# A change to a kernel

A Trainium2 kernel in raw Bass. Each change is traced through the code before it is run; then its result is given, and at the end why.

## The inputs

From the reference program:

~~~python
kernel_name = 'mk_adaln_d1_jaxref_r2_58bae6'
_drawn_inputs = setup_inputs
def setup_inputs(seed: int=0):
    np.random.seed(seed)
    _w = jnp.asarray
    def _L0_attn_setup():
        import jax, jax.numpy as jnp
        import numpy as np
        B, T, D, H = (4, 512, 512, 16)
        key = jax.random.key(seed)
        ks = jax.random.split(key, 7)
        x = jax.random.normal(ks[0], (B, T, D), dtype=jnp.float32)
        scale = 0.02
        Wq = jax.random.normal(ks[1], (D, D), dtype=jnp.float32) * scale
        Wk = jax.random.normal(ks[2], (D, D), dtype=jnp.float32) * scale
        Wv = jax.random.normal(ks[3], (D, D), dtype=jnp.float32) * scale
        bq = jax.random.normal(ks[4], (D,), dtype=jnp.float32) * scale
        bk = jax.random.normal(ks[5], (D,), dtype=jnp.float32) * scale
        bv = jax.random.normal(ks[6], (D,), dtype=jnp.float32) * scale
        temperature = jnp.ones((H, 1, 1), dtype=jnp.float32)
        return {'x': x, 'Wq': Wq, 'bq': bq, 'Wk': Wk, 'bk': bk, 'Wv': Wv, 'bv': bv, 'temperature': temperature}
    _L0_attn_in = _L0_attn_setup()
    def _L0_ffn_setup():
        import jax, jax.numpy as jnp
        import numpy as np
        CAPACITY_FACTOR = 0.5
        key = jax.random.key(seed)
        ks = jax.random.split(key, 5)
        B, S, D, F = (4, 2048, 512, 2048)
        scale_in = 1.0 / np.sqrt(D)
        scale_ff = 1.0 / np.sqrt(F)
        return {'hidden_states': jax.random.normal(ks[0], (B, S, D), dtype=jnp.float32), 'w_router': jax.random.normal(ks[1], (D,), dtype=jnp.float32) * scale_in, 'W1': jax.random.normal(ks[2], (D, F), dtype=jnp.float32) * scale_in, 'b1': jnp.zeros((F,), dtype=jnp.float32), 'W2': jax.random.normal(ks[3], (F, D), dtype=jnp.float32) * scale_ff, 'b2': jnp.zeros((D,), dtype=jnp.float32)}
    _L0_ffn_in = _L0_ffn_setup()
    _L0_c = _w((lambda *s: np.random.randn(*s).astype(np.float32) * 0.05)(8, 512))
    _L0_wmod = _w((lambda *s: np.random.randn(*s).astype(np.float32) * 0.05)(512, 6 * 512) * 512 ** (-0.5))
    _d = {'L0_attn_x': _L0_attn_in['x'], 'L0_attn_Wq': _L0_attn_in['Wq'], 'L0_attn_bq': _L0_attn_in['bq'], 'L0_attn_Wk': _L0_attn_in['Wk'], 'L0_attn_bk': _L0_attn_in['bk'], 'L0_attn_Wv': _L0_attn_in['Wv'], 'L0_attn_bv': _L0_attn_in['bv'], 'L0_attn_temperature': _L0_attn_in['temperature'], 'L0_ffn_w_router': _L0_ffn_in['w_router'], 'L0_ffn_W1': _L0_ffn_in['W1'], 'L0_ffn_b1': _L0_ffn_in['b1'], 'L0_ffn_W2': _L0_ffn_in['W2'], 'L0_ffn_b2': _L0_ffn_in['b2'], 'L0_c': _L0_c, 'L0_wmod': _L0_wmod}
    _x0 = _d['L0_attn_x']
    _d['L0_attn_x'] = jax.random.normal(jax.random.fold_in(jax.random.key(seed), 1), (8, 1024, 512), dtype=_x0.dtype)
    del _x0
    return _d
def setup_inputs(seed=0):
    import zlib
    import numpy as np
    out = dict(_drawn_inputs(seed))
    spreads = {'L0_attn_temperature': (1.0, 0.6), 'L0_ffn_b1': (0.0, 0.8), 'L0_ffn_b2': (0.0, 0.711)}
    factors = {'L0_attn_Wq': 6.634,
     'L0_attn_bq': 8.0,
     'L0_attn_Wk': 7.442,
     'L0_attn_bk': 8.0,
     'L0_attn_Wv': 7.631,
     'L0_attn_bv': 8.0}
    for name, (base, spread) in spreads.items():
        noise = np.random.default_rng([zlib.crc32(name.encode()), seed]).standard_normal(out[name].shape)
        drawn = base * np.exp(spread * noise) if base else spread * noise
        out[name] = jnp.asarray(drawn.astype(out[name].dtype))
    for name, factor in factors.items():
        out[name] = (out[name] * factor).astype(out[name].dtype)
    return out
~~~

## The kernel

This version passes the check below. Parts that the changes do not touch are left out, as marked.

~~~python
from contextlib import ExitStack
import concourse.bass as bass
from concourse import mybir
P = 128
B, T, D = 8, 1024, 512
H = 16
DH = D // H
F = 2048
KEEP = T // 2
CC = D // P
FC = F // P
HG = P // DH
TG = HG * DH * 2
GB = T // TG
NG = B * GB
NQ = T // P
WS = 64.0
QN_AFTER = 0
X1 = 3
NUM = 3
EPS = 1e-5
RING = 5
BIG = 1.0e6
GATE_MIN = 0.25
TB = T // P
PAD = (GB - 1) * 2 * P
ALU = mybir.AluOpType
ACT = mybir.ActivationFunctionType
AX = mybir.AxisListType
# ... lines 30 to 33 left out
class Ranks:
    def __init__(self, nc, ctx):
        def sb(name, shape, dt=F32):
            return ctx.enter_context(nc.sbuf_tensor(name, shape, dt))
        def sem(name):
            return ctx.enter_context(nc.semaphore(name))
# ... lines 40 to 60 left out
def count_above(nc, dve, r, t, count):
    if t >= 1:
        dve.wait_ge(r.s_cmp, count(2 * TB, 2 * t - 1))
    nc.vector.tensor_scalar(r.cmp_out[:, 0], r.srow[:], r.s8[:, t:t + 1], 0.0, ALU.is_gt, ALU.add,
                            accum_out=r.above[:, t:t + 1]).then_inc(r.s_cmp, 1)
    if t >= 1:
        dve.wait_ge(r.s_cmp, count(2 * TB, 2 * t))
    at = PAD - (t // 2) * 2 * P
    nc.vector.scalar_tensor_tensor(out=r.cmp_out[:, 1], in0=r.srow[:], scalar=r.s8[:, t:t + 1],
                                   in1=r.earlier[:, t % 2, at:at + TB * P], op0=ALU.is_equal, op1=ALU.mult,
                                   accum_out=r.ties[:, t:t + 1]).then_inc(r.s_cmp, 1)
def find_slots(nc, dve, r, tokens_b, count):
# ... lines 73 to 82 left out
def store_kept(nc, r, sel_rows):
    for t in range(TB):
        nc.gpsimd.indirect_dma_start(sel_rows, bass.IndirectOffsetOnAxis(r.slot[:, t:t + 1], 0), r.tok8[:, t, :], None,
                                     bounds_check=B * KEEP - 1, oob_is_err=False).then_inc(r.s_sel, 16)
def attention_phase(nc, x, w_qkv, b_qkv, temperature, w_router, c, w_mod, out, h_rows, mod_rows, sel_rows, score_rows, r):
# ... lines 88 to 93 left out
    with ExitStack() as ctx:
        def sb(name, shape, dt):
            return ctx.enter_context(nc.sbuf_tensor(name, shape, dt))
        def pb(name, shape):
            return ctx.enter_context(nc.psum_tensor(name, shape, F32))
        def sem(name):
            return ctx.enter_context(nc.semaphore(name))
# ... lines 101 to 129 left out
        qn = sb("qn", [P, 2, HG, DH], F32)
        probs = sb("probs", [P, 2, HG, T], F32)
        nmax = sb("nmax", [P, 2, HG], F32)
        rsum = sb("rsum", [P, 2, HG], F32)
        nhalf = sb("nhalf", [P, 2], F32)
        rhalf = sb("rhalf", [P, 2], F32)
        rinv = sb("rinv", [P, 2, HG], F32)
        x2 = sb("x2", [P, 2, D], F32)
        stats2 = sb("stats2", [P, 2, 6], F32)
        mv2 = sb("mv2", [P, 2, 2], F32)
        var2 = sb("var2", [P, 2], F32)
        nmean2 = sb("nmean2", [P, 2], F32)
        rstd2 = sb("rstd2", [P, 2], F32)
        hbuf = sb("hbuf", [P, 2, 2, D], F32)
        base = sb("base", [P, 2, 2, D], F32)
        dot_out = sb("dot_out", [P, 2, D], F32)
        c_sb = sb("c_sb", [B, D], F32)
        c_e = sb("c_e", [B, D], F32)
        cT = sb("cT", [P, CC, B], F32)
        mod_b = base[0:B].rearrange("b i p d -> b (i p) d")
        mod_t = sb("mod_t", [B, 2, D], F32)
        sign, size = hbuf[0:B, 0, 0], hbuf[0:B, 0, 1]
        acc = pb("acc", [P, 2 * D])
        sc = pb("sc", [P, RING, D])
        pj = pb("pj", [P, D])
        s_c = sem("s_c")
        s_in = sem("s_in")
        s_w = [sem(f"s_w{i}") for i in range(3)]
        s_wm = [sem(f"s_wm{i}") for i in range(6)]
        s_x = [sem(f"s_x{i}") for i in range(4)]
        s_rows = sem("s_rows")
        s_modst = sem("s_modst")
        s_stk = [[sem(f"s_stk{k}{i}") for i in range(2)] for k in range(2)]
        s_st = [sem(f"s_st{i}") for i in range(2)]
        s_id = sem("s_id")
        s_idle = sem("s_idle")
        s_const = sem("s_const")
        s_v = sem("s_v")
        s_wsplit = sem("s_wsplit")
        s_ce = sem("s_ce")
        s_silu = sem("s_silu")
        s_ct = sem("s_ct")
        s_ctc = sem("s_ctc")
        s_mod = sem("s_mod")
        s_modc = sem("s_modc")
        s_modv = sem("s_modv")
        s_mt = sem("s_mt")
        s_zero = sem("s_zero")
        s_sc = sem("s_sc")
        s_exps = sem("s_exps")
        s_tok = sem("s_tok")
        s_halves = sem("s_halves")
        s_sum = sem("s_sum")
        s_bias = sem("s_bias")
        s_table = sem("s_table")
        s_now = sem("s_now")
        s_bn1 = sem("s_bn1")
        s_var1 = sem("s_var1")
        s_r1 = sem("s_r1")
        s_xhat = sem("s_xhat")
        t_pe = sem("t_pe")
        t_evac = sem("t_evac")
        s_hi = sem("s_hi")
        s_ht = sem("s_ht")
        kv_pe = sem("kv_pe")
        kv_evac = sem("kv_evac")
        kv_hi = sem("kv_hi")
        kv_split = sem("kv_split")
        q_pe = sem("q_pe")
        q_evac = sem("q_evac")
        score_pe = sem("score_pe")
        max_done = sem("max_done")
        exp_done = sem("exp_done")
        inv_done = sem("inv_done")
        qn_done = sem("qn_done")
        pv_done = sem("pv_done")
        acc_free = sem("acc_free")
        x2_done = sem("x2_done")
        s_bn2 = sem("s_bn2")
        s_agg1 = sem("s_agg1")
        s_agg2 = sem("s_agg2")
        s_dot = sem("s_dot")
        s_var2 = sem("s_var2")
        s_r2 = sem("s_r2")
        s_xh2 = sem("s_xh2")
        s_hm = sem("s_hm")
        post_done = sem("post_done")
        block = ctx.enter_context(nc.Block())
        wm_stage = [probs[:, j // 2, 2 * (j % 2):2 * (j % 2) + 2, :].rearrange("p a (b n) -> p (a b) n", n=D) for j in range(4)]
        wm_stage += [stacks[1][:, j].bitcast(F32).rearrange("p a n -> p (a n)").rearrange("p (c n) -> p c n", c=CC) for j in range(2)]
        w_stage = [stacks[0][:, j].bitcast(F32).rearrange("p a n -> p (a n)").rearrange("p (c n) -> p c n", c=CC) for j in range(2)]
        w_stage += [hbuf[:].rearrange("p a b n -> p (a b) n")]
        bias_stage = dot_out
        MOD_ORDER = (1, 0, 2, 3, 4, 5)
        UNITS = GB * NQ * HG
        def banks(u):
            return 2 * (u % UNITS) % RING, (2 * (u % UNITS) + 1) % RING
        def wraps(u):
            return banks(u)[1] == 0
        def wrapped(u):
            return sum(wraps(k) for k in range(u))
        def scores_at(u):
            a, z = banks(u)
            return sc[:, a:z + 1, :].rearrange("p a n -> p (a n)")
        def last_user(u, bank):
            return next(d for d in range(1, 4) if bank in banks(u - d))
        WRAPS = wrapped(UNITS)
        @block.sync
        def _(sp):
            for i in range(2):
                sp.sem_inc(s_st[i], 16)
            sp.dma_start(c_sb[:], c).then_inc(s_c, 16)
            sp.dma_start(xt[0][:], x_g[0]).then_inc(s_x[0], 16)
            def stage_mod(j):
                m = MOD_ORDER[j]
                sp.dma_start(wm_stage[j], w_mod[:, m * D:(m + 1) * D].rearrange("(c p) n -> p c n", p=P)).then_inc(s_wm[j], 16)
            stage_mod(0)
            stage_mod(1)
            for k, w in enumerate((Wk, Wv)):
                sp.dma_start(w_stage[k], w.rearrange("(c p) n -> p c n", p=P)).then_inc(s_w[k], 16)
            for k, b_kv in enumerate((bk, bv)):
                for row in (0, DH):
                    sp.dma_start(bias_stage[row:row + 1, k, :], b_kv.partition_broadcast(1)).then_inc(s_in, 16)
            sp.dma_start(router_row[:], w_router.partition_broadcast(P)).then_inc(s_in, 16)
            with nc.allow_non_contiguous_dma(reason="512 biases and 16 temperatures, once"):
                sp.dma_start(bq_col[:], bq.rearrange("(c p) -> p c", p=P)).then_inc(s_in, 16)
                t_hq = temperature.rearrange("(g q) a b -> q (g a b)", q=HG)
                for hq in range(HG):
                    sp.dma_start(temp_col[DH * hq:DH * (hq + 1), :], t_hq[hq].partition_broadcast(DH)).then_inc(s_in, 16)
            stage_mod(2)
            sp.dma_start(w_stage[2], Wq.rearrange("(c p) n -> p c n", p=P)).then_inc(s_w[2], 16)
            sp.dma_start(xt[1][:], x_g[1]).then_inc(s_x[1], 16)
            for j in range(3, 6):
                stage_mod(j)
            sp.dma_start(xt[2][:], x_g[2]).then_inc(s_x[2], 16)
            def replicate(m_par, k, split_count):
                src, parts = ((k16, (0, 0, 1, 1)), (v16, (0, 1, 0, 1)))[k]
                sp.wait_ge(kv_split, split_count)
                for hq in range(HG):
                    for blk in range(P // DH):
                        sp.dma_start(stacks[m_par][DH * blk:DH * (blk + 1), k, hq, :],
                                     src[DH * hq:DH * (hq + 1), parts[blk], :]).then_inc(s_stk[k][m_par], 16)
            def store_rows(n, par):
                sp.dma_start(h_g[n], hbuf[:, par]).then_inc(s_st[par], 16)
                sp.dma_start(out_g[n], base[:, par]).then_inc(s_st[par], 16)
            sp.wait_ge(s_wsplit, 6)
            replicate(0, 0, 2)
            replicate(0, 1, 4)
            sp.wait_ge(s_modv, 1)
            sp.dma_start(mod_rows, mod_b).then_inc(s_modst, 16)
            sp.wait_ge(s_modst, 16)
            with sp.Fori(0, B) as b:
                ahead = [sp.snap(b * GB + g + 3 if g + 3 < GB else ((b + 1) % B) * GB + (g + 3) % GB) for g in range(GB)]
                before = [sp.snap(b * GB + g - 1 if g >= 1 else ((b + B - 1) % B) * GB + GB - 1) for g in range(GB)]
                for g in range(GB):
                    sp.wait_ge(x2_done, b * GB + g + 1)
                    sp.dma_start(xt[(g + 3) % 4][:], x_g[ahead[g]]).then_inc(s_x[(g + 3) % 4], 16)
                    sp.wait_ge(pv_done, b * GB * NQ + g * NQ + 1)
                    sp.sem_inc(s_idle, 1)
                    replicate((g + 1) % 2, 0, b * GB * 4 + 4 * (g + 1) + 2)
                    replicate((g + 1) % 2, 1, b * GB * 4 + 4 * (g + 1) + 4)
                    sp.wait_ge(post_done, b * GB + g + 1)
                    store_rows(before[g], (g + 1) % 2)
                    if g == 0:
                        for j in range(4):
                            sp.dma_start(rows[:, j, :], mod_rows[b, j].partition_broadcast(P)).then_inc(s_rows, 16)
            def store_scores(bs):
                with nc.allow_non_contiguous_dma(reason="4 byte scores, a few thousand in all"):
                    for k in bs:
                        at = 2 + k * TB
                        sp.dma_start(score_rows[k].rearrange("(t p) -> p t", p=P), scores[:, at:at + TB]).then_inc(s_sc, 16)
            store_scores(range(B - 1))
            sp.wait_ge(s_sc, 16 * (B - 1))
            sp.dma_start(r.srow[:], score_rows[0].partition_broadcast(P)).then_inc(r.s_srow, 16)
            sp.wait_ge(s_dot, 2 * NG + 2)
            store_scores([B - 1])
            sp.wait_ge(post_done, NG + 1)
            store_rows(NG - 1, (NG - 1) % 2)
            sp.wait_ge(s_sc, 16 * B)
            for i in range(2):
                sp.wait_ge(s_st[i], 32 * (NG // 2 + i) + 16)
                for k in range(2):
                    sp.wait_ge(s_stk[k][i], 256 * (NG // 2 + 1 - i))
            for i in range(4):
                sp.wait_ge(s_x[i], 16 * (NG // 4 + (i < 3)))
        def stk_count(b, g_next):
            return b * (256 * GB // 2) + 256 * (g_next // 2 + 1)
        @block.tensor
        def _(pe):
            def scores_of(quad_g, i, hq, unit, u):
                par = quad_g % 2
                for half, bank in enumerate(banks(u)):
                    ago = last_user(u, bank)
                    if u >= 0 or unit + 2 > ago:
                        pe.wait_ge(exp_done, unit + 2 - ago)
                    mm = nc.tensor.matmul(sc[:, bank, :],
                                          stacks[par][:, 0, hq, i * P:(i + 1) * P],
                                          stacks[par][:, 1, hq, half * D:(half + 1) * D], start=True, stop=True)
                mm.then_inc(score_pe, 1)
            def kv_slice(par, kk):
                w, p = (wk16, wv16)[kk // 2], kk % 2
                nc.tensor.matmul(pj[:], ones16[:], bias16[:, kk // 2, :], start=True, stop=False)
# ... lines 332 to 349 left out
            def t_slice(s):
                for ci in range(2):
                    for p in range(2):
                        mm = nc.tensor.transpose(pj[:, ci * 2 * P + p * P:ci * 2 * P + (p + 1) * P],
                                                 xhat[:, p, (2 * s + ci) * P:(2 * s + ci + 1) * P], ident[:])
                mm.then_inc(t_pe, 1)
            def whole(piece):
                for _ in piece:
                    pass
            def pv_half(g, i, half):
                for hq in range(HG):
                    mm = nc.tensor.matmul(acc[DH * hq:DH * (hq + 1), half * D:(half + 1) * D],
                                          qn[:, i % 2, hq, :], probs[:, i % 2, hq, half * D:(half + 1) * D],
                                          start=(i == 0), stop=(i == NQ - 1))
                if half == 1:
                    mm.then_inc(pv_done, 1)
# ... lines 366 to 373 left out
            def modulate(j):
                pe.wait_ge(s_wm[j], 16)
                for cc in range(CC):
                    mm = nc.tensor.matmul(mod_banks[j % 4], cT[:, cc, :], wm_stage[j][:, cc, :], start=(cc == 0), stop=(cc == CC - 1))
                mm.then_inc(s_mod, 1)
# ... lines 379 to 415 left out
            with pe.Fori(0, B) as b:
                for g in range(GB):
                    n4 = b * (GB * 4) + 4 * (g + 1)
                    n2 = b * (GB * 2) + 2 * (g + 1)
                    for i in range(NQ):
# ... lines 421 to 423 left out
                        bank_free = ((q_evac, n2), (kv_evac, n4 + 1), (kv_evac, n4 + 2), (kv_evac, n4 + 3),
                                     (kv_evac, n4 + 4), (t_evac, n2 + 3), (t_evac, n2 + 4), (q_evac, n2 + 1))[i]
                        qg, qi = (g, i + 1) if i + 1 < NQ else (g + 1, 0)
                        u = (g * NQ + i) * HG
                        unit = b * UNITS + u + HG
                        if qi == 0:
                            for k in range(2):
# ... lines 431 to 437 left out
                        if piece is None:
                            t_slice(i - 4)
                        else:
                            next(piece)
                        scores_of(qg, qi, 1, unit + 1, u + 1)
                        if piece is not None:
# ... lines 444 to 452 left out
        def _(act):
# ... lines 454 to 457 left out
            def evac_kv(g, kk, count, free):
                act.wait_ge(kv_pe, count)
                if free is not None:
                    act.wait_ge(kv_split, free)
                nc.scalar.activation(kv32[kk % 2][:], pj[:], ACT.Identity,
                                     scale=tempw_col[:, g:g + 1] if kk < 2 else 1.0 / WS).then_inc(kv_evac, 1)
            def evac_t(s, count):
                act.wait_ge(t_pe, count)
                for ci in range(2):
                    cc = 2 * s + ci
                    a = nc.scalar.activation(hT32[:, cc, :], pj[:, ci * 2 * P:(ci + 1) * 2 * P], ACT.Identity,
                                             bias=mod_now[:, CC + cc:CC + cc + 1], scale=mod_now[:, cc:cc + 1])
                a.then_inc(t_evac, 1)
            def evac_q(par, s, count):
                act.wait_ge(q_pe, count)
                for ci in range(2):
                    cc = 2 * s + ci
                    a = nc.scalar.activation(qT[par][:, cc, :], pj[:, ci * 2 * P:(ci + 1) * 2 * P], ACT.Identity,
                                             bias=bq_col[:, cc:cc + 1], scale=1.0 / WS)
                a.then_inc(q_evac, 1)
            def exp_unit(par, hq, count, u):
                act.wait_ge(max_done, count)
                if wraps(u):
                    for half, (bank, total) in enumerate(zip(banks(u), (rsum[:, par, hq:hq + 1], rhalf[:, par:par + 1]))):
                        a = nc.scalar.activation(probs[:, par, hq, half * D:(half + 1) * D], sc[:, bank, :], ACT.Exp,
                                                 bias=nmax[:, par, hq:hq + 1], accum_out=total)
                else:
                    a = nc.scalar.activation(probs[:, par, hq, :], scores_at(u), ACT.Exp,
                                             bias=nmax[:, par, hq:hq + 1], accum_out=rsum[:, par, hq:hq + 1])
                a.then_inc(exp_done, 1)
# ... lines 488 to 492 left out
            for kk in range(4):
                evac_kv(0, kk, kk + 1, kk - 1 if kk >= 2 else None)
            act.wait_ge(s_ht, 1)
            evac_t(0, 3)
            evac_t(1, 4)
            evac_q(0, 0, 1)
            evac_q(0, 1, 2)
            for hq in range(HG):
                exp_unit(0, hq, hq + 1, hq - HG)
            with act.Fori(0, B) as b:
                for g in range(GB):
                    n4 = b * (GB * 4) + 4 * (g + 1)
                    n2 = b * (GB * 2) + 2 * (g + 1)
                    for i in range(NQ):
                        act.wait_ge(pv_done, b * (GB * NQ) + g * NQ + i + 1)
                        u = (g * NQ + i) * HG
                        for hq in range(HG):
                            exp_unit((i + 1) % 2, hq, b * UNITS + u + HG + hq + 1, u + hq)
                            if hq != (0 if i in (4, 5) else 1):
                                continue
                            if i < 4:
                                evac_kv((g + 1) % GB, i, n4 + i + 1, n4 + i - 1)
                            elif i < 6:
                                if i == 4 and g == 2:
                                    act.wait_ge(t_evac, n2 + 2)
                                    nc.scalar.activation(mod_now[:], mod_table[:, b + 1, :], ACT.Identity).then_inc(s_now, 1)
                                if i == 4:
                                    act.wait_ge(s_ht, b * GB + g + 2)
                                    act.wait_ge(s_now, b + 1 + (g >= 2))
                                evac_t(i - 4, n2 + i - 1)
                            else:
                                evac_q((g + 1) % 2, i - 6, n2 + i - 5)
            act.wait_ge(s_dot, 2 * NG)
            nc.scalar.activation(r.e_neg[:, 0:(B - 1) * TB], scores[:, 2:2 + (B - 1) * TB], ACT.Exp, scale=-1.0).then_inc(s_exps, 1)
            act.wait_ge(s_dot, 2 * NG + 2)
            nc.scalar.activation(r.e_neg[:, (B - 1) * TB:], scores[:, 2 + (B - 1) * TB:], ACT.Exp, scale=-1.0).then_inc(s_exps, 1)
        @block.vector
        def _(dve):
            nc.vector.memset(acc[:], 0.0)
            nc.vector.memset(warm[:], 0.0).then_inc(s_const, 1)
            nc.vector.memset(minus_half[:], -0.5).then_inc(s_const, 1)
            dve.wait_ge(s_ce, 1)
            nc.vector.tensor_scalar(mod_t[:, 0, :], c_e[:], 1.0, None, ALU.add).then_inc(s_v, 1)
            dve.wait_ge(s_v, 1)
            nc.vector.reciprocal(mod_t[:, 1, :], mod_t[:, 0, :]).then_inc(s_v, 1)
            dve.wait_ge(s_v, 2)
            nc.vector.tensor_tensor(c_e[:], c_sb[:], mod_t[:, 1, :], ALU.mult).then_inc(s_silu, 1)
            dve.wait_ge(s_ct, 1)
            nc.vector.tensor_copy(cT[:], pj[:, 0:CC * B].rearrange("p (c b) -> p c b", b=B)).then_inc(s_ctc, 1)
            def wait_alone(s, count):
                dve.wait_ge(s, count)
                dve.sem_inc(s_idle, 1)
            def stats_of_x(buf, p, loads):
                dve.wait_ge(s_x[buf], loads)
                nc.vector.bn_stats(stats1[:, p, :], xt[buf][:, p, :]).then_inc(s_bn1, 1)
            def aggregate(count):
                wait_alone(s_bn1, count * 2)
                for p in range(2):
                    st = nc.vector.bn_aggr(mv1[:, p, :], stats1[:, p, :])
                st.then_inc(s_agg1, 1)
                dve.wait_ge(s_agg1, count)
                nc.vector.tensor_scalar(var1[:], mv1[:, :, 1], EPS, None, ALU.add)
                nc.vector.tensor_scalar(nmean1[:], mv1[:, :, 0], -1.0, None, ALU.mult).then_inc(s_var1, 1)
            for p in range(2):
                stats_of_x(0, p, 16)
            aggregate(1)
            mod_banks = [sc[0:B, j, :] for j in range(4)]
            dve.wait_ge(s_mod, 1)
            nc.vector.tensor_scalar(mod_t[:, 0, :], mod_banks[0], 1.0, None, ALU.add)
            dve.wait_ge(s_mod, 2)
            nc.vector.tensor_copy(mod_t[:, 1, :], mod_banks[1]).then_inc(s_mt, 1)
            dve.wait_ge(s_ct, 2)
            tab = sc[:, 4, 0:2 * CC * B].rearrange("p (k b) -> p b k", b=B)
            nc.vector.tensor_copy(mod_table[:, B, :], tab[:, B - 1, :])
            nc.vector.tensor_copy(mod_now[:], tab[:, 0, :]).then_inc(s_now, 1)
            nc.vector.tensor_copy(mod_table[:, 0:B, :], tab).then_inc(s_table, 1)
            for k, (w16, st) in enumerate(zip((wk16, wv16, wq16), w_stage)):
                dve.wait_ge(s_w[k], 16)
                nc.vector.tensor_scalar(w16[:, 0], st, WS, None, ALU.mult).then_inc(s_wsplit, 1)
                dve.wait_ge(s_wsplit, 2 * k + 1)
                nc.vector.scalar_tensor_tensor(out=w16[:, 1], in0=st, scalar=WS, in1=w16[:, 0],
                                               op0=ALU.mult, op1=ALU.subtract).then_inc(s_wsplit, 1)
                if k == 0:
                    dve.wait_ge(s_in, 10 * 16)
                    nc.vector.tensor_scalar(tempw_col[:], temp_col[:], 1.0 / WS, None, ALU.mult).then_inc(s_bias, 1)
                    dve.wait_ge(s_bias, 2)
                    lo_row = slice(DH, DH + 1)
                    nc.vector.tensor_scalar(bias16[0:1], bias_stage[0:1], WS, None, ALU.mult)
                    nc.vector.tensor_scalar(bias16[lo_row], bias_stage[lo_row], WS, None, ALU.mult).then_inc(s_v, 1)
                    dve.wait_ge(s_v, 3)
                    nc.vector.scalar_tensor_tensor(out=bias16[lo_row], in0=bias_stage[lo_row], scalar=WS, in1=bias16[lo_row],
                                                   op0=ALU.mult, op1=ALU.subtract).then_inc(s_bias, 1)
            def row_max(par, hq, count, b, u):
                dve.wait_ge(score_pe, count)
                dst = nmax[:, par, hq:hq + 1]
                if wraps(u):
                    for half, bank in enumerate(banks(u)):
                        r = nc.vector.tensor_reduce(nhalf[:, half:half + 1], sc[:, bank, :], AX.X, ALU.max, negate=True)
                    r.then_inc(s_halves, 1)
                    dve.wait_ge(s_halves, 1 if u < 0 else b * WRAPS + (wrapped(u) + 2))
                    nc.vector.tensor_tensor(dst, nhalf[:, 0:1], nhalf[:, 1:2], ALU.min).then_inc(max_done, 1)
                else:
                    nc.vector.tensor_reduce(dst, scores_at(u), AX.X, ALU.max, negate=True).then_inc(max_done, 1)
            dve.wait_ge(s_xhat, 1)
            for p in range(2):
                stats_of_x(1, p, 16)
            aggregate(2)
            for k, (row, add) in enumerate(((0, 0.0), (2, 0.0), (1, 1.0), (3, 0.0))):
                dve.wait_ge(s_mod, k + 3)
                last = nc.vector.tensor_scalar(mod_b[:, row, :], mod_banks[(k + 2) % 4], add, None, ALU.add)
            last.then_inc(s_modc, 1)
            dve.wait_ge(s_modc, 1)
            v = 3
            for row in (0, 3):
                gate = mod_b[:, row, :]
                nc.vector.tensor_scalar(sign, gate, 0.0, 2.0, ALU.is_ge, ALU.mult).then_inc(s_v, 1)
                nc.vector.scalar_tensor_tensor(out=size, in0=gate, scalar=-1.0, in1=gate, op0=ALU.mult, op1=ALU.max).then_inc(s_v, 1)
                dve.wait_ge(s_v, v + 2)
                nc.vector.tensor_scalar(sign, sign, -1.0, None, ALU.add).then_inc(s_v, 1)
                dve.wait_ge(s_v, v + 3)
                nc.vector.scalar_tensor_tensor(out=gate, in0=size, scalar=GATE_MIN, in1=sign,
                                               op0=ALU.max, op1=ALU.mult).then_inc(s_v, 1)
                dve.wait_ge(s_v, v + 4)
                v += 4
            nc.vector.tensor_copy(size, sign).then_inc(s_modv, 1)
            for hq in range(HG):
                row_max(0, hq, hq + 1, 0, hq - HG)
            def dot_router(p, b, g):
                nc.vector.scalar_tensor_tensor(out=dot_out[:, p], in0=hbuf[:, (g + 1) % 2, p, :], scalar=1.0, in1=router_row[:],
                                               op0=ALU.mult, op1=ALU.mult,
                                               accum_out=scores[:, bass.ds(b * (2 * GB) + 2 * g + p, 1)]).then_inc(s_dot, 1)
            def gated(b, g):
                dve.wait_ge(pv_done, b * (GB * NQ) + g * NQ + 1)
                if g == 1:
                    dve.wait_ge(s_rows, b * 64 + 64)
                nc.vector.tensor_tensor(x2[:], acc[:].rearrange("q (p n) -> q p n", p=2),
                                        rows[:, 0:1, :].broadcast_to([P, 2, D]), ALU.mult).then_inc(acc_free, 1)
            def stats_of_x2(b, g, p):
                dve.wait_ge(x2_done, b * GB + g + 1)
                nc.vector.bn_stats(stats2[:, p, :], x2[:, p, :]).then_inc(s_bn2, 1)
            def aggregate2(b, g):
                wait_alone(s_bn2, b * (2 * GB) + 2 * (g + 1))
                for p in range(2):
                    st = nc.vector.bn_aggr(mv2[:, p, :], stats2[:, p, :])
                st.then_inc(s_agg2, 1)
                dve.wait_ge(s_agg2, b * GB + g + 1)
                nc.vector.tensor_scalar(var2[:], mv2[:, :, 1], EPS, None, ALU.add)
                nc.vector.tensor_scalar(nmean2[:], mv2[:, :, 0], -1.0, None, ALU.mult).then_inc(s_var2, 1)
            def whole_sum(par, hq, b, u):
                dve.wait_ge(exp_done, b * UNITS + u + HG + 2)
                total = rsum[:, par, hq:hq + 1]
                nc.vector.tensor_tensor(total, total, rhalf[:, par:par + 1], ALU.add).then_inc(s_sum, 1)
            def q_over_sums(b, g, i):
                u = (g * NQ + i) * HG
                for hq in range(2, HG):
                    if wraps(u - HG + hq):
                        whole_sum(i % 2, hq, b, u - HG + hq)
                dve.wait_ge(exp_done, b * UNITS + u + HG + 1)
                if any(wraps(u - HG + hq) for hq in range(HG)):
                    dve.wait_ge(s_sum, b * WRAPS + (wrapped(u) + 1))
                nc.vector.reciprocal(rinv[:, i % 2, :], rsum[:, i % 2, :]).then_inc(inv_done, 1)
                if i == 0:
                    dve.wait_ge(q_evac, b * (2 * GB) + 2 * (g + 1))
                dve.wait_ge(inv_done, b * (GB * NQ) + g * NQ + i + 1)
                nc.vector.tensor_tensor(
                    qn[:, i % 2], qT[g % 2][:, i % CC, (i // CC) * P:(i // CC + 1) * P].rearrange("p (h j) -> p h j", j=DH),
                    rinv[:, i % 2, :].unsqueeze(2).broadcast_to([P, HG, DH]), ALU.mult).then_inc(qn_done, 1)
            dve.wait_ge(s_xhat, 2)
            for p in range(2):
                stats_of_x(2, p, 16)
            aggregate(3)
            with dve.Fori(0, B) as b:
                for g in range(GB):
                    for i in range(NQ):
                        par = (i + 1) % 2
                        u = (g * NQ + i) * HG
                        unit = b * UNITS + u + HG
                        for hq in range(HG):
                            row_max(par, hq, unit + hq + 1, b, u + hq)
                            if hq >= 2 and wraps(u + hq - 2):
                                whole_sum(par, hq - 2, b, u + hq - 2)
                            if hq == 0 and i == 0:
                                gated(b, g)
                            if hq == QN_AFTER:
                                q_over_sums(b, g, i)
                            if hq == 1 and 1 <= i <= 2:
                                stats_of_x2(b, g, i - 1)
                            if hq == 2 and i == 2:
                                aggregate2(b, g)
                            if hq == 1 and X1 <= i <= X1 + 1:
                                if i == X1:
                                    dve.wait_ge(s_xhat, b * GB + g + 3)
                                stats_of_x((g + 3) % 4, i - X1, b * 16 + 16 * ((g + 3) // 4 + 1))
                            if hq == 2 and i == X1 + 1:
                                aggregate(b * GB + g + 4)
                            if hq == 1 and i >= 6:
                                dve.wait_ge(post_done, b * GB + g + 1)
                                dot_router(i - 6, b, g)
            gated(B, 0)
            for p in range(2):
                stats_of_x2(B, 0, p)
            aggregate2(B, 0)
            def weights(part, count):
                dve.wait_ge(s_exps, count)
                nc.vector.tensor_scalar(r.e_neg[:, part], r.e_neg[:, part], 1.0, None, ALU.add).then_inc(s_tok, 1)
                dve.wait_ge(s_tok, 2 * count)
                nc.vector.reciprocal(r.tokens[:, part, 1], r.e_neg[:, part]).then_inc(s_tok, 1)
            dve.wait_ge(r.s_const, 2)
            nc.vector.tensor_copy(r.tokens[:, :, 0], r.tok_i[:]).then_inc(s_tok, 1)
            nc.vector.memset(r.first[:], 0.0)
            nc.vector.tensor_copy(r.s8[:], scores[:, 2:2 + TB])
            weights(slice(0, (B - 1) * TB), 1)
            dve.wait_ge(s_tok, 3)
            dve.wait_ge(r.s_srow, 16)
            for t in range(TB):
                count_above(nc, dve, r, t, lambda per, off: off)
            find_slots(nc, dve, r, r.tokens[:, 0:TB, :], lambda per, off: off)
            dve.wait_ge(post_done, NG + 1)
            for p in range(2):
                dot_router(p, B, 0)
            weights(slice((B - 1) * TB, B * TB), 2)
        @block.gpsimd
        def _(pool):
            nc.gpsimd.memset(ident[:], 0.0).then_inc(s_id, 1)
            pool.wait_ge(s_id, 1)
            nc.gpsimd.affine_select(out=ident[:], in_=ident[:], compare_op=ALU.not_equal, fill=1.0, base=0,
                                    pattern=[[-1, P]], channel_multiplier=1).then_inc(s_id, 1)
            pool.wait_ge(s_const, 2)
            nc.gpsimd.memset(ones16[:], 1.0)
            nc.gpsimd.memset(bias16[:], 0.0).then_inc(s_bias, 1)
            nc.gpsimd.iota(r.tok_i[:], pattern=[[2 * P, NG], [1, 2]], base=0, channel_multiplier=2)
            for p in range(2):
                nc.gpsimd.memset(r.earlier[:, p, 0:PAD + 2 * P], 1.0)
                last = nc.gpsimd.memset(r.earlier[:, p, PAD + 2 * P:], 0.0)
            last.then_inc(r.s_const, 1)
            pool.wait_ge(r.s_const, 1)
            for p in range(2):
                for pp in range(2):
                    part = r.earlier[:, p, PAD + pp * P:PAD + (pp + 1) * P]
                    last = nc.gpsimd.affine_select(out=part, in_=part, compare_op=ALU.is_ge if p > pp else ALU.is_gt, fill=0.0,
                                                   base=0, pattern=[[-1, P]], channel_multiplier=1)
            last.then_inc(r.s_const, 1)
            nc.gpsimd.memset(rows[:], 0.0)
            nc.gpsimd.memset(xt[3][:], 0.0).then_inc(s_zero, 1)
            def wait_alone(s, count):
                pool.wait_ge(s, count)
                pool.sem_inc(s_idle, 1)
            def normed(dst, src, var, nmean, rstd, s_var, s_r, s_out, count):
                pool.wait_ge(s_var, count)
                nc.gpsimd.tensor_tensor(rstd[:], var[:], minus_half[:], ALU.pow).then_inc(s_r, 1)
                wait_alone(s_r, count)
                for p in range(2):
                    last = nc.gpsimd.tensor_scalar(dst[:, p, :], src[:, p, :], nmean[:, p:p + 1], rstd[:, p:p + 1], ALU.add, ALU.mult)
                last.then_inc(s_out, 1)
            def split_hT(par, count, t_count):
                wait_alone(t_evac, t_count)
                nc.gpsimd.tensor_scalar(hT16[par][:, 0], hT32[:], 1.0, None, ALU.mult).then_inc(s_hi, 1)
                pool.wait_ge(s_hi, count)
                nc.gpsimd.tensor_tensor(hT16[par][:, 1], hT32[:], hT16[par][:, 0], ALU.subtract).then_inc(s_ht, 1)
            def split_kv(kk, count):
                dst = (k16, v16)[kk // 2][:, :, (kk % 2) * D:(kk % 2 + 1) * D]
                wait_alone(kv_evac, count)
                nc.gpsimd.tensor_scalar(dst[:, 0], kv32[kk % 2][:], 1.0, None, ALU.mult).then_inc(kv_hi, 1)
                pool.wait_ge(kv_hi, count)
                nc.gpsimd.tensor_tensor(dst[:, 1], kv32[kk % 2][:], dst[:, 0], ALU.subtract).then_inc(kv_split, 1)
# ... lines 758 to 765 left out
            def residual(b, g):
                pool.wait_ge(acc_free, b * GB + g + 1)
                nc.gpsimd.tensor_tensor(x2[:], x2[:], xt[(g + 3) % 4][:], ALU.add).then_inc(x2_done, 1)
            def normed_before(b, g):
                par = (g + 1) % 2
                pool.wait_ge(s_st[par], b * (32 * GB // 2) + 32 * (g // 2) + 16)
                normed(hbuf[:, par], x2, var2, nmean2, rstd2, s_var2, s_r2, s_xh2, b * GB + g + 1)
            def times_row(dst, a, row, op, done):
                nc.gpsimd.tensor_tensor(dst, a, rows[:, row:row + 1, :].broadcast_to([P, 2, D]), op).then_inc(s_hm, 1)
                pool.wait_ge(s_hm, done)
            def h_of_before(b, g):
                h = hbuf[:, (g + 1) % 2]
                pool.wait_ge(s_xh2, b * GB + g + 1)
                times_row(h, h, 1, ALU.mult, b * (3 * GB) + 3 * g + 1)
                times_row(h, h, 2, ALU.add, b * (3 * GB) + 3 * g + 2)
            def base_of_before(b, g):
                par = (g + 1) % 2
                times_row(base[:, par], hbuf[:, par], 3, ALU.mult, b * (3 * GB) + 3 * g + 3)
                nc.gpsimd.tensor_tensor(base[:, par], base[:, par], x2[:], ALU.add).then_inc(post_done, 1)
# ... lines 785 to 804 left out
def ffn_phase(nc, W1, b1, W2, b2, out, h_rows, sel_rows, mod_rows, score_rows, r):
    out_rows = out.rearrange("b t d -> (b t) d")
    sel_b = sel_rows.rearrange("(b k s) w -> b s k w", b=B, s=P)
    KT = KEEP // P
    with ExitStack() as ctx:
        def sb(name, shape, dt):
            return ctx.enter_context(nc.sbuf_tensor(name, shape, dt))
        def pb(name, shape):
            return ctx.enter_context(nc.psum_tensor(name, shape, F32))
        def sem(name):
            return ctx.enter_context(nc.semaphore(name))
# ... lines 816 to 861 left out
        def batches(eng, body):
            with eng.Fori(0, B // 2 - 1) as bb:
                for par in range(2):
                    body(bb, par, False, False)
            for par in range(2):
                body(B // 2 - 1, par, par == 1, True)
        def n_of(bb, par, per, off):
            return bb * (2 * per) + (per * par + off)
        @block.sync
        def _(sp):
            def load_kept(bb, par):
                with nc.allow_non_contiguous_dma(reason="number and weight of 512 tokens"):
                    sp.wait_ge(r.s_sel, n_of(bb, par, 16 * TB, 16 * TB))
                    sp.dma_start(kept[:, par], sel_b[bb * 2 + par]).then_inc(s_kept[par], 16)
            def load_scores(bat):
                sp.dma_start(r.srow[:], score_rows[bat].partition_broadcast(P)).then_inc(r.s_srow, 16)
            for j in range(8):
                if j == 5:
                    load_kept(0, 0)
                    load_scores(1)
                if j < 4:
                    src = W1[:, j * D:(j + 1) * D].rearrange("(c p) n -> p c n", p=P)
                else:
                    src = W2[(j - 4) * 4 * P:(j - 3) * 4 * P, :].rearrange("(k p) n -> p k n", p=P)
                    sp.wait_ge(w_lo, j - 3)
                sp.dma_start(stage[:, j % 4], src).then_inc(s_stage[j], 16)
                if j == 3:
                    sp.dma_start(b2_row[:], b2.partition_broadcast(P)).then_inc(s_b, 16)
                    with nc.allow_non_contiguous_dma(reason="2048 biases, once"):
                        sp.dma_start(b1_col[:], b1.rearrange("(f p) -> p f", p=P)).then_inc(s_b, 16)
            def body(bb, par, last, peeled):
                sp.wait_ge(y_done, n_of(bb, par, KT, 0) + 1)
                sp.dma_start(gb_row[:, par], mod_rows[bb * 2 + par, 3].partition_broadcast(P)).then_inc(s_gb[par], 16)
                if not last:
                    load_kept(bb + (par == 1), 1 - par)
                if not peeled:
                    load_scores(bb * 2 + par + 2)
            batches(sp, body)
            for i in range(2):
                sp.wait_ge(s_out[i], 16 * KT * B // 2)
        @block.tensor
        def _(pe):
            def transpose_kept(bb, par, cc):
                if cc == 0:
                    pe.wait_ge(s_gh[par], bb * (16 * KT) + 16 * KT)
                if cc >= 2:
                    pe.wait_ge(ft_lo, n_of(bb, par, CC, cc - 1))
                for kt in range(KT):
                    mm = nc.tensor.transpose(aux[cc % 2][:, kt * P:(kt + 1) * P], hs[:, par, kt, cc * P:(cc + 1) * P], id2[:])
                mm.then_inc(ft_pe, 1)
            def ff1(bb, par, f):
                pe.wait_ge(gelu_done, n_of(bb, par, FC, f + 1))
                if f % 4 == 0:
                    pe.wait_ge(w_lo, f // 4 + 1)
                terms = [(cc, a, z) for cc in range(CC) for z, a in ((0, 0), (0, 1), (1, 0))]
                for t, (cc, a, z) in enumerate(terms):
                    mm = nc.tensor.matmul(ff[f % 2][:], w1_16[:, z, cc, f * P:(f + 1) * P], fT16[:, par, a, cc, :],
                                          start=(t == 0), stop=(t == len(terms) - 1))
                mm.then_inc(ff1_pe, 1)
            def ff2(bb, par, f):
                if f % 4 == 0:
                    pe.wait_ge(w_lo, 4 + f // 4 + 1)
                if f == 0:
                    pe.wait_ge(acc_out, n_of(bb, par, KT, 0) + 1)
                pe.wait_ge(g_split, n_of(bb, par, FC, f + 3))
                for kt in range(KT):
                    for t, (a, z) in enumerate(((0, 0), (0, 1), (1, 0))):
                        mm = nc.tensor.matmul(acc[kt][:], g16[:, f % 2, a, kt * P:(kt + 1) * P], w2_16[:, z, f, :],
                                              start=(f == 0 and t == 0), stop=(f == FC - 1 and t == 2))
                mm.then_inc(ff2_pe, 1)
            pe.wait_ge(s_c2, 2)
            for cc in range(CC):
                transpose_kept(0, 0, cc)
            def body(bb, par, last, peeled):
                pe.wait_ge(ft_lo, n_of(bb, par, CC, CC))
                for f in range(FC):
                    ff1(bb, par, f)
                    if f >= 1:
                        ff2(bb, par, f - 1)
                    if not last and f >= FC - CC:
                        transpose_kept(bb + (par == 1), 1 - par, f - (FC - CC))
                ff2(bb, par, FC - 1)
            batches(pe, body)
        @block.scalar
        def _(act):
            def high_part(j):
                act.wait_ge(s_stage[j], 16)
                if j < 4:
                    dst = w1_16[:, 0, :, j * D:(j + 1) * D]
                else:
                    dst = w2_16[:, 0, 4 * (j - 4):4 * (j - 3), :]
                nc.scalar.activation(dst, stage[:, j % 4], ACT.Identity, scale=WS).then_inc(w_hi, 1)
            def kept_high(bb, par, cc):
                act.wait_ge(ft_pe, n_of(bb, par, CC, cc + 1))
                nc.scalar.activation(fT16[:, par, 0, cc, :], aux[cc % 2][:], ACT.Identity).then_inc(ft_hi, 1)
            act.wait_ge(s_d, 1)
            nc.scalar.activation(warm2[:], warm2[:], ACT.Gelu_apprx_tanh).then_inc(gelu_done, 2)
            for j in range(8):
                high_part(j)
            for cc in range(CC):
                kept_high(0, 0, cc)
            act.wait_ge(s_b, 32)
            def body(bb, par, last, peeled):
                for f in range(FC):
                    act.wait_ge(g_split, n_of(bb, par, FC, f + 1))
                    act.wait_ge(ff1_pe, n_of(bb, par, FC, f + 1))
                    nc.scalar.activation(g32[:, f % 2, :], ff[f % 2][:], ACT.Gelu_apprx_tanh, bias=b1_col[:, f:f + 1],
                                         scale=1.0 / WS).then_inc(gelu_done, 1)
                    if not last and f > FC - CC:
                        kept_high(bb + (par == 1), 1 - par, f - (FC - CC) - 1)
                if not last:
                    kept_high(bb + (par == 1), 1 - par, CC - 1)
            batches(act, body)
        @block.vector
        def _(dve):
# ... lines 977 to 980 left out
            def low_part(j):
                dve.wait_ge(w_hi, j + 1)
                if j < 4:
                    hi, lo = (w1_16[:, z, :, j * D:(j + 1) * D] for z in range(2))
                else:
                    hi, lo = (w2_16[:, z, 4 * (j - 4):4 * (j - 3), :] for z in range(2))
                nc.vector.scalar_tensor_tensor(out=lo, in0=stage[:, j % 4], scalar=WS, in1=hi, op0=ALU.mult,
                                               op1=ALU.subtract).then_inc(w_lo, 1)
            def numbers(bb, par):
                dve.wait_ge(s_kept[par], bb * 16 + 16)
                nc.vector.tensor_copy(kept_i[:, par], kept[:, par, :, 0]).then_inc(s_ids, 1)
            def kept_low(bb, par, cc):
                dve.wait_ge(ft_hi, n_of(bb, par, CC, cc + 1))
                nc.vector.tensor_tensor(fT16[:, par, 1, cc, :], aux[cc % 2][:], fT16[:, par, 0, cc, :], ALU.subtract).then_inc(ft_lo, 1)
# ... lines 995 to 1000 left out
            def body(bb, par, last, peeled):
# ... lines 1002 to 1029 left out
                if not last:
                    return
                for kt in range(KT):
                    if kt == 0:
# ... lines 1034 to 1039 left out
        def _(pool):
            nc.gpsimd.memset(id2[:], 0.0).then_inc(s_c2, 1)
            pool.wait_ge(s_c2, 1)
            nc.gpsimd.affine_select(out=id2[:], in_=id2[:], compare_op=ALU.not_equal, fill=1.0, base=0,
                                    pattern=[[-1, P]], channel_multiplier=1).then_inc(s_c2, 1)
            def wait_alone(s, count):
                pool.wait_ge(s, count)
                pool.sem_inc(s_idle, 1)
            def gather(bb, par):
                wait_alone(s_ids, n_of(bb, par, 1, 1))
                for kt in range(KT):
                    nc.gpsimd.indirect_dma_start(hs[:, par, kt, :], None, h_rows,
                                                 bass.IndirectOffsetOnAxis(kept_i[:, par, kt:kt + 1], 0)).then_inc(s_gh[par], 16)
                for kt in range(KT):
                    nc.gpsimd.indirect_dma_start(bs[:, par, kt, :], None, out_rows,
                                                 bass.IndirectOffsetOnAxis(kept_i[:, par, kt:kt + 1], 0)).then_inc(s_gbs[par], 16)
            store_kept(nc, r, sel_rows)
            gather(0, 0)
            def body(bb, par, last, peeled):
                if not last:
                    wait_alone(r.s_slot, n_of(bb, par, 1, 2))
                    store_kept(nc, r, sel_rows)
                    gather(bb + (par == 1), 1 - par)
                pool.wait_ge(s_gb[par], bb * 16 + 16)
                for kt in range(KT):
                    yk = y[:, par, kt, :]
                    pool.wait_ge(acc_out, n_of(bb, par, KT, kt + 1) + 1)
                    nc.gpsimd.tensor_tensor(yk, yk, gb_row[:, par], ALU.mult).then_inc(y_gb, 1)
                    if last:
                        continue
                    wait_alone(y_gb, n_of(bb, par, KT, kt + 1))
                    nc.gpsimd.tensor_scalar(yk, yk, kept[:, par, kt, 1:2], None, ALU.mult).then_inc(y_w, 1)
                    if kt == 0:
                        pool.wait_ge(s_gbs[par], bb * (16 * KT) + 16 * KT)
                        pool.sem_inc(s_idle, 1)
                    pool.wait_ge(y_w, n_of(bb, par, KT, kt + 1))
                    nc.gpsimd.tensor_tensor(yk, yk, bs[:, par, kt, :], ALU.add).then_inc(y_done, 1)
                for kt in range(KT):
                    wait_alone(y_done, n_of(bb, par, KT, kt + 1) + 1)
                    nc.gpsimd.indirect_dma_start(out_rows, bass.IndirectOffsetOnAxis(kept_i[:, par, kt:kt + 1], 0), y[:, par, kt, :],
                                                 None).then_inc(s_out[par], 16)
                wait_alone(s_out[par], bb * (16 * KT) + 16 * KT)
            batches(pool, body)
def bass_adaln_block(nc, x, Wq, bq, Wk, bk, Wv, bv, temperature, w_router, W1, b1, W2, b2, c, wmod, out):
    h_rows = nc.dram_tensor("h_rows", (B * T, D), F32, kind="Internal").ap()
    mod_rows = nc.dram_tensor("mod_rows", (B, 4, D), F32, kind="Internal").ap()
    sel_rows = nc.dram_tensor("sel_rows", (B * KEEP, 2), F32, kind="Internal").ap()
    score_rows = nc.dram_tensor("score_rows", (B, T), F32, kind="Internal").ap()
    with ExitStack() as ctx:
        r = Ranks(nc, ctx)
        attention_phase(nc, x, (Wq, Wk, Wv), (bq, bk, bv), temperature, w_router, c, wmod, out, h_rows, mod_rows, sel_rows,
                        score_rows, r)
        ffn_phase(nc, W1, b1, W2, b2, out, h_rows, sel_rows, mod_rows, score_rows, r)
_INS = ['L0_attn_x', 'L0_attn_Wq', 'L0_attn_bq', 'L0_attn_Wk', 'L0_attn_bk', 'L0_attn_Wv', 'L0_attn_bv', 'L0_attn_temperature',
        'L0_ffn_w_router', 'L0_ffn_W1', 'L0_ffn_b1', 'L0_ffn_W2', 'L0_ffn_b2', 'L0_c', 'L0_wmod']
def kernel(**inputs):
# ... lines 1096 to 1101 left out
    for name in _INS:
        a = _np.ascontiguousarray(inputs[name])
        arrays[f"in_{name}"] = a
        args.append(nc.dram_tensor(f"in_{name}", a.shape, _mybir.dt.from_np(a.dtype), kind="ExternalInput").ap())
    args.append(nc.dram_tensor("out_0", (B, T, D), F32, kind="ExternalOutput").ap())
    bass_adaln_block(nc, *args)
    r = _run(nc, [arrays], core_ids=[0])
    return r.results[0]["out_0"]
~~~

## The check

Each version is built for the chip and then run in the instruction-level simulator with its race detector on. The run must end, and the outputs must be finite and agree with the reference within bounds. A version can fail by a data race, a semaphore race, a deadlock, NaN or inf, wrong values, a read of memory that it has not written, or a refusal by the build. The simulator fills memory that was never written with NaN and refuses most reads of bytes that still belong to an earlier tile.

## Change 1, to the kernel above

~~~diff
--- before.py
+++ after.py
@@ -222,18 +222,25 @@
         bias_stage = dot_out
         MOD_ORDER = (1, 0, 2, 3, 4, 5)
         UNITS = GB * NQ * HG
+        firsts, at, skips = [], 0, 0
+        for u in range(UNITS):
+            if at == RING - 1 and skips <= (u - 16) // (UNITS // GB):
+                at, skips = 0, skips + 1
+            firsts.append(at)
+            at = (at + 2) % RING
+        assert (2 * UNITS + skips) % RING == 0
         def banks(u):
-            return 2 * (u % UNITS) % RING, (2 * (u % UNITS) + 1) % RING
+            return firsts[u % UNITS], (firsts[u % UNITS] + 1) % RING
         def wraps(u):
             return banks(u)[1] == 0
         def wrapped(u):
-            return sum(wraps(k) for k in range(u))
+            return sum(wraps(k) for k in range(-HG, u))
         def scores_at(u):
             a, z = banks(u)
             return sc[:, a:z + 1, :].rearrange("p a n -> p (a n)")
         def last_user(u, bank):
-            return next(d for d in range(1, 4) if bank in banks(u - d))
-        WRAPS = wrapped(UNITS)
+            return next(d for d in range(1, 6) if bank in banks(u - d))
+        WRAPS = wrapped(UNITS) - wrapped(0)
         @block.sync
         def _(sp):
             for i in range(2):
@@ -589,7 +596,7 @@
                     for half, bank in enumerate(banks(u)):
                         r = nc.vector.tensor_reduce(nhalf[:, half:half + 1], sc[:, bank, :], AX.X, ALU.max, negate=True)
                     r.then_inc(s_halves, 1)
-                    dve.wait_ge(s_halves, 1 if u < 0 else b * WRAPS + (wrapped(u) + 2))
+                    dve.wait_ge(s_halves, wrapped(u) + 1 if u < 0 else b * WRAPS + (wrapped(u) + 1))
                     nc.vector.tensor_tensor(dst, nhalf[:, 0:1], nhalf[:, 1:2], ALU.min).then_inc(max_done, 1)
                 else:
                     nc.vector.tensor_reduce(dst, scores_at(u), AX.X, ALU.max, negate=True).then_inc(max_done, 1)
@@ -649,7 +656,7 @@
                         whole_sum(i % 2, hq, b, u - HG + hq)
                 dve.wait_ge(exp_done, b * UNITS + u + HG + 1)
                 if any(wraps(u - HG + hq) for hq in range(HG)):
-                    dve.wait_ge(s_sum, b * WRAPS + (wrapped(u) + 1))
+                    dve.wait_ge(s_sum, b * WRAPS + wrapped(u))
                 nc.vector.reciprocal(rinv[:, i % 2, :], rsum[:, i % 2, :]).then_inc(inv_done, 1)
                 if i == 0:
                     dve.wait_ge(q_evac, b * (2 * GB) + 2 * (g + 1))
@@ -657,6 +664,9 @@
                 nc.vector.tensor_tensor(
                     qn[:, i % 2], qT[g % 2][:, i % CC, (i // CC) * P:(i // CC + 1) * P].rearrange("p (h j) -> p h j", j=DH),
                     rinv[:, i % 2, :].unsqueeze(2).broadcast_to([P, HG, DH]), ALU.mult).then_inc(qn_done, 1)
+            for hq in range(2):
+                if wraps(hq - HG):
+                    whole_sum(0, hq, 0, hq - HG)
             dve.wait_ge(s_xhat, 2)
             for p in range(2):
                 stats_of_x(2, p, 16)
~~~

### Trace

**Step 1. The diff in order.**
- Hunk 1: adds `firsts`, `at`, `skips` and an assert. `banks` reads the table, so the five PSUM banks of `sc` are dealt differently. `wrapped` counts from -HG, `last_user` looks back up to 5, and `WRAPS` becomes a difference.
- Hunk 2: the `s_halves` count in `row_max`.
- Hunk 3: the `s_sum` count in `q_over_sums`.
- Hunk 4: a new prologue `whole_sum(0, hq, 0, hq - HG)` for hq 0 and 1. It touches `rsum[:, 0, hq]`, `rhalf[:, 0]`, `s_sum`.

**Step 2. The table.** UNITS = 4·8·4 = 128 and the divisor is 32. For u < 16, `(u - 16) // 32` is -1, so firsts run 0,2,4,1,3,0,2,4,... with 4 at u = 2, 7, 12. At u = 17 `at` is 4 and 0 <= 0, so firsts[17] = 0 and skips = 1. Then 18:2, 19:4 (1 <= 0 is false, so it stays), 20:1, 21:3. Fours continue at 24, ..., 44. At 49, 1 <= 1 gives the second skip, then fours at 51, ..., 76. The third is at 81 (fours 83, ..., 108) and the fourth at 113 (fours 115, 120, 125). Skips = 4, and 256 + 4 = 260 is a multiple of 5, so the assert holds. The last entries are 123:0, 124:2, 125:4, 126:1, 127:3, and the next would be 0, which is firsts[0]. The seam is continuous.

Wraps in one round: 3 + 6 + 6 + 6 + 3 = 24. The prologue units -4..-1 take entries 124..127, banks (2,3), (4,0), (1,2), (3,4), so only u = -3 wraps. wrapped(0) = 1, wrapped(128) = 25, WRAPS = 24.

**Step 3. Can `last_user` run out or name the wrong unit?** At u = 17 banks 0 and 1 both belong to 15, distance 2. At 18 banks 2 and 3 belong to 16. At 19 bank 0 belongs to 17, and bank 4 was last in 14 (3,4), distance 5, which `range(1, 6)` includes. At 20 bank 1 is distance 3 and bank 2 distance 2. The other skips have the same surroundings. At u = 0, bank 0 belongs to 125 (distance 3) and bank 1 to 126 (distance 2). `next` always finds a value.

`pe.wait_ge(exp_done, unit + 2 - ago)` asks for the exp of exactly that unit, given the one extra count that `whole_sum`'s `u + HG + 2` also assumes. That exp waited on `max_done`, so the DVE read is over as well. The PSUM page forbids TensorE writing a bank in the same quadrants where ScalarE or VectorE reads; this wait keeps them apart. Neighbouring units share no bank, so DVE on unit v and ACT on v-1 do not collide either.

**Step 4. Prologue guards.** Unit 0 (banks 2,3): ages 3 and 2; 2 > 3 and 2 > 2 are false, so no wait. Unit 1 (4,0): bank 0 waits for count 1. Unit 2 (1,2): bank 2 waits for 2, which is unit 0. Unit 3 (3,4): bank 3 waits for 2, bank 4 for 3. All correct.

Question: are banks 2 and 3 free of modulation data at unit 0? The old unit 0 had entry 124 → 248 % 5 = 3, banks (3,4). DVE reads the second-round banks in the order 2, 3, 0, 1 and signals only at the end, `last.then_inc(s_modc, 1)`. Any DVE increment that orders a write of bank 3 after its second-round read is also after the earlier read of bank 2, and in fact comes with or after the reads of 0 and 1. Bank 4's reader ended at `s_table`, earlier still. The PE wait itself lies in left-out lines, but the passing kernel needs one before bank 3, and it covers all five banks.

**Step 5. `s_halves`.** At u = -3: wrapped(-3) = 0, wait for 1, first increment, met. At b = 0, u = 2: 1 + 1 = 2, second increment. At u = 19: wrapped is 4 (-3, 2, 7, 12), wait for 5, fifth increment. At b = 1, u = 2: 24 + 1 + 1 = 26; one round gives 1 + 24 = 25 before it, so 26 is this one. At b = 7, u = 125: 168 + 24 + 1 = 193 = 1 + 8·24. Every wait names its own increment, so the minimum reads both finished halves.

**Step 6. Is every wrapping unit summed once, before its reciprocal?** Positions 0 and 1 are summed in their own tile at hq 2 and 3, and positions 2 and 3 in the next tile's `q_over_sums`. Unit -3 has position 1 and no loop tile of its own, so without hunk 4 its `rsum` would lack a half. The new loop calls it for hq = 1: `exp_unit(0, 1, ...)` wrote `rsum[:, 0, 1:2]` and `rhalf[:, 0:1]`. The wait is exp_done >= -3 + 4 + 2 = 3. It adds two SBUF fp32 columns, which is legal on VectorE. hq = 0 does not wrap.

Counts: `q_over_sums` at b = 0, u = 0 waits for wrapped(0) = 1, met by the new sum. At u = 4: u = 2 is summed inside the call, total 2 = wrapped(4). At u = 20: 19 has position 3, total 5 = wrapped(20). At b = 1, u = 0: unit 125 was summed at hq = 3 of the last tile (124 + 3 - 2 = 125), total 25 = 24 + 1. Each wait equals the exact total, neither early nor unreachable.

**Step 7. Parity and reuse of `rhalf`.** Wraps are at least 5 apart, so no tile of four has two. A tile's parity is `(i + 1) % 2` in both ACT and DVE, and `i % 2` for the previous tile. Unit -3 and unit 125 lie in parity 0, matching `whole_sum(0, ...)`. The next parity-0 wrap after -3 is u = 7, in tile 1. ACT's exps there wait on `pv_done` for tile -1, which follows `qn_done`, the reciprocal, and the wait on `s_sum`. The old `rhalf` value has been read by then. The same chain holds two tiles on anywhere.

**Step 8. Deadlock?** DVE waits for exp of u+hq-2 after `row_max` of u+hq. Every unit in the table has one bank of age 2, including 17, 18, 19, 20, 0 and 1, so those scores were already issued after that exp, and the wait is met on arrival. For -3 in the prologue, unit 3's bank 4 needed exp_done 3, and DVE has finished all four `row_max`. The old seam had age 1 (127 on 4,0; 0 on 0,1), and that tighter wait is gone.

**Step 9. Names and addresses.** `at` and `u` at function level are shadowed by locals in `store_scores` and the parameters. `scores_at` is called only where no wrap occurs, so it slices at most 3:5. `whole_sum` is defined before the new loop. No tensor grows.

**Step 10. Forecast.** No count, bank or parity disagrees. The riskiest new access is the prologue sum of unit -3, together with its read of `rhalf[:, 0]`; `whole_sum`'s exp_done wait of 3 and the `s_sum` wait for 1 close it. Some doubt remains over left-out PE prologue lines. The version is expected to pass.

Verdict before the run: it passes the check (chance of passing: 92 in 100).

### Result

The version passed the check.

## Why change 1 passed

A near version deadlocked:

~~~text
DeadlockException: Deadlock detected!
simulate(): machine quiescent with 8 timeline(s) still parked — deadlock:
  Core 0: DVE waits for an instruction of its own.
  The program has branches, so an instruction said to be still to come may never run.
  Core 0: DVE is stuck at I-3325 (Reciprocal, kernel.py:660): s_sum (Sem147) is 0 and must be >= 1. DVE I-3355 (TensorTensor, kernel.py:651) would add 1, but comes 15 instructions after this wait, on the same engine; 23 more instructions would add to it.
[cut]
~~~

From that version to this one:

~~~diff
--- before.py
+++ after.py
@@ -235,5 +235,5 @@
             return banks(u)[1] == 0
         def wrapped(u):
-            return sum(wraps(k) for k in range(u))
+            return sum(wraps(k) for k in range(-HG, u))
         def scores_at(u):
             a, z = banks(u)
@@ -241,5 +241,5 @@
         def last_user(u, bank):
             return next(d for d in range(1, 6) if bank in banks(u - d))
-        WRAPS = wrapped(UNITS)
+        WRAPS = wrapped(UNITS) - wrapped(0)
         @block.sync
         def _(sp):
@@ -597,5 +597,5 @@
                         r = nc.vector.tensor_reduce(nhalf[:, half:half + 1], sc[:, bank, :], AX.X, ALU.max, negate=True)
                     r.then_inc(s_halves, 1)
-                    dve.wait_ge(s_halves, 1 if u < 0 else b * WRAPS + (wrapped(u) + 2))
+                    dve.wait_ge(s_halves, wrapped(u) + 1 if u < 0 else b * WRAPS + (wrapped(u) + 1))
                     nc.vector.tensor_tensor(dst, nhalf[:, 0:1], nhalf[:, 1:2], ALU.min).then_inc(max_done, 1)
                 else:
@@ -657,5 +657,5 @@
                 dve.wait_ge(exp_done, b * UNITS + u + HG + 1)
                 if any(wraps(u - HG + hq) for hq in range(HG)):
-                    dve.wait_ge(s_sum, b * WRAPS + (wrapped(u) + 1))
+                    dve.wait_ge(s_sum, b * WRAPS + wrapped(u))
                 nc.vector.reciprocal(rinv[:, i % 2, :], rsum[:, i % 2, :]).then_inc(inv_done, 1)
                 if i == 0:
@@ -665,4 +665,7 @@
                     qn[:, i % 2], qT[g % 2][:, i % CC, (i // CC) * P:(i // CC + 1) * P].rearrange("p (h j) -> p h j", j=DH),
                     rinv[:, i % 2, :].unsqueeze(2).broadcast_to([P, HG, DH]), ALU.mult).then_inc(qn_done, 1)
+            for hq in range(2):
+                if wraps(hq - HG):
+                    whole_sum(0, hq, 0, hq - HG)
             dve.wait_ge(s_xhat, 2)
             for p in range(2):
~~~

Unit -3 is where this could most easily break. The new table gives the prologue units -4..-1 banks (2,3), (4,0), (1,2), (3,4), so position 1 wraps. In the passing kernel, `2 * (u % UNITS) % RING` made position 3 (unit -1) wrap.

`q_over_sums` sums only `for hq in range(2, HG)` of the previous tile. Positions 0 and 1 are left to `if hq >= 2 and wraps(u + hq - 2)` inside their own loop tile, and the prologue tile has none. The added `whole_sum(0, hq, 0, hq - HG)` supplies that sum and the first `s_sum` increment. The first reciprocal then waits for `wrapped(0)` = 1 and meets it.

The near version lacked that call. Its wait at b = 0, u = 0 was `wrapped(u) + 1` = 0 + 1, the same value 1. The message fits: the Reciprocal is stuck with `s_sum` at 0, and the next TensorTensor that would add comes 15 instructions later on the same in-order engine. That one and "23 more" make the 24 wraps of the loop body. Recounting from -HG and dropping the +1 leave the waits for wrapping units unchanged, so the call is what removes the deadlock.

The deciding rule comes from the code: every wrapping unit needs one sum before its tile's reciprocal. The message confirms it.

On a chip. No chip run of this version is shown, and a pass in the simulator leaves that open.

The trace in hindsight. The forecast was right. Step 6 decided it: unit -3 "has position 1 and no loop tile of its own", and the new loop sums it after exp_done 3.

Recounted: 24 wraps per round, wrapped(0) = 1, `s_halves` ending at 193, `s_sum` 5 at u = 20 and 25 at b = 1, u = 0. Age 5 occurs at unit 19, bank 4.

Step 4 rests on left-out PE prologue waits for banks 2 and 3. Steps 3 and 7 use initial counts of `exp_done` and `pv_done` whose lines are left out. The result settles these doubts for the simulator only.

To carry over. When a ring's dealing order changes, recompute which prologue units land on the special case, and check that each has code that handles it and supplies the increment its first loop wait counts.
